# A change to a kernel

A Trainium2 kernel in raw Bass. Each change is traced through the code before it is run; then its result is given, and at the end why.

## The inputs

From the reference program:

~~~python
kernel_name = 'mk_flamingo_gated_d1_seqx_r4_1c551d'
~~~

The reference program's inputs, by name, type and shape:

~~~text
x: float32 [32, 128, 256]
ctx_768: float32 [32, 128, 192]
g_xattn: float32 [1]
g_ffn: float32 [1]
L0_xattn_Wq: float32 [256, 1024]
L0_xattn_Wk: float32 [192, 1024]
L0_xattn_Wv: float32 [192, 1024]
L0_xattn_Wo: float32 [1024, 256]
L0_xattn_bo: float32 [256]
L0_ffn_gate_w: float32 [8, 256]
L0_ffn_fc1_w: float32 [8, 1024, 256]
L0_ffn_fc1_b: float32 [8, 1, 1024]
L0_ffn_fc2_w: float32 [8, 1024, 256]
L0_ffn_fc2_b: float32 [8, 1, 256]
~~~

## The kernel

This version passes the check below. Parts that the changes do not touch are left out, as marked.

~~~python
import concourse.bass as bass
from concourse import mybir
from contextlib import ExitStack
P = 128
B, S, D, DE = 32, 128, 256, 192
HEADS, DH = 16, 64
INNER = HEADS * DH
E, H = 8, 1024
N = B * S
CAP = 2 * ((N + E - 1) // E)
EPS = 1e-5
SCALE = 1.0 / 8.0
GB = 4
NG = B // GB
TOK = GB * S
NP = HEADS // 2
DK = D // P
HALF = INNER // 2
R2 = DE - P
HK = H // P
EH = CAP // P
W = D + 2
BIG = 65536.0
V_AHEAD = 2
ROUND_UP = (20480 - 18464) // 4
# ... lines 26 to 31 stand in the diff
    def mark(self, ins):
        ins.then_inc(self.sem, 1)
        self.n += 1
        return self.n
    def after(self, n=None):
        self.eng.wait_ge(self.sem, self.base + (self.n if n is None else n))
    def enter(self, base):
        self.base, self.n = base, 0
STEPS = NG * NP
# ... lines 41 to 49 left out
def gated_block(nc, x, ctxT, g_x, g_f, wq, wk, wv, wo, bo, gateT, fc1T, fc1b, fc2, fc2b, out):
    f32 = mybir.dt.float32
    disp = nc.dram_tensor("disp", [E * CAP, W], f32, kind="Internal").ap()
# ... lines 53 to 55 left out
    with ExitStack() as keep:
        def sem(name):
            return keep.enter_context(nc.semaphore(name))
        fixed = keep.enter_context(nc.sbuf_tensor("fixed", [P, W + 2], f32))
        blank, tanh_g = fixed[:, 0:W], fixed[:, W:W + 2]
        taken = keep.enter_context(nc.sbuf_tensor("taken", [P, 2, 2, E], f32))
        ident = keep.enter_context(nc.sbuf_tensor("ident", [P, P], f32))
        first = keep.enter_context(nc.sbuf_tensor("first", [P, E, EH], f32))
        keep.enter_context(nc.sbuf_tensor("round_up", [P, ROUND_UP], f32))
        w1_raw = keep.enter_context(nc.sbuf_tensor("w1_raw", [P, DK, H], f32))
        w2_raw = keep.enter_context(nc.sbuf_tensor("w2_raw", [P, HK, D], f32))
        w1_split = [keep.enter_context(nc.sbuf_tensor(f"w1_split{n}", [P, DK, H], mybir.dt.float32r)) for n in range(2)]
        w2_split = [keep.enter_context(nc.sbuf_tensor(f"w2_split{n}", [P, HK, D], mybir.dt.float32r)) for n in range(2)]
        s_e0_lo = sem("e0_lo")
# ... lines 70 to 81 left out
def attention(nc, ctx, block, sem, x_v, out_v, disp, ctxT, g_x, g_f, wq, wk, wv, wo, bo, gateT, fc1T, fc2, shared):
    f32, f32r, i32, u32 = mybir.dt.float32, mybir.dt.float32r, mybir.dt.int32, mybir.dt.uint32
    ALU, ACT, AX = mybir.AluOpType, mybir.ActivationFunctionType, mybir.AxisListType.X
    def sb(name, shape, dt=f32):
        return ctx.enter_context(nc.sbuf_tensor(name, shape, dt))
    s_e0_lo, first, blank, taken, tanh_g, ident, w1_raw, w2_raw, w1_split, w2_split = shared
    (wq_h, wq_l), (wo_h, wo_l) = w1_split, w2_split
# ... lines 89 to 95 left out
    c_raw = sb("c_raw", [P, 2, TOK])
    work = sb("work", [P, 2 * 1024])
    probs = [work[:, 0:1024].rearrange("p (s k) -> p s k", s=8), sb("probs_odd", [P, 2 * GB, P])]
    xn2T = work[:, 1024:2048].rearrange("p (k t) -> p k t", k=DK)
    rows = sb("rows", [P, 3, GB, D])
    xn, xr, x1 = (rows[:, n] for n in range(3))
    flat_rows = rows.rearrange("p a b d -> p a (b d)")
    q_sb, k_sb = sb("q_sb", [P, TOK]), [sb(f"k_sb{par}", [P, TOK]) for par in range(2)]
    pT = sb("pT", [P, 2, TOK])
    sb("line_up", [P, LINE_UP])
    aT_h, aT_l = sb("aT_h", [P, NP, TOK], f32r), sb("aT_l", [P, NP, TOK], f32r)
# ... lines 107 to 112 stand in the diff
    gate_sb = sb("gate_sb", [P, DK, E])
    stats1, mv1, rstd1 = sb("stats1", [P, GB, 6]), sb("mv1", [P, GB, 2]), sb("rstd1", [P, GB])
    stats2, mv2, rstd2 = sb("stats2", [P, GB, 6]), sb("mv2", [P, GB, 2]), sb("rstd2", [P, GB])
    var1, var2, mhalf = sb("var1", [P, GB]), sb("var2", [P, GB]), sb("mhalf", [P, GB])
    shift1 = sb("shift1", [P, GB])
    negmax = sb("negmax", [P, 2, 8])
# ... lines 119 to 131 stand in the diff
    def ps(name):
        return ctx.enter_context(nc.psum_tensor(name, [P, TOK], f32))
    key_bank, value_bank, query_bank, out_bank = ps("key_bank"), ps("value_bank"), ps("query_bank"), ps("out_bank")
    score = [ps("score0"), ps("score1")]
    probT = [ps("probT0"), ps("probT1")]
    (
        s_consts, s_wo_in, s_c_in, s_x_in, s_xr_in, s_small_in, s_w_hi,
        s_w_lo, s_tanh, s_bias_o, s_blank, s_q_ready, s_k_ready, s_v_ready, s_s_ready, s_pt_ready,
        s_av_ready, s_o_ready, s_xt_ready, s_lg_ready, s_pr_ready, s_packed, s_f_ready, s_at_hi,
        s_f_hi, s_q_done, s_k_done, s_v_done, s_pt_done0, s_pt_done1, s_at_split, s_f_split, s_negmax,
        s_exp, s_p_ready, s_o_done, s_xa_done, s_xb_done, s_lg_done, s_pr_done, s_first_done, s_stats1,
        s_rstd1, s_xn_ready, s_stats2, s_rstd2, s_xn2_ready, s_mask_ready, s_gdiff, s_gexp,
        s_slot_ready, s_blank_out, s_disp, s_disp_done, s_c_ready, s_xr_ready, s_x1_out, s_w_rest,
        s_dve_self, s_pool_self, s_dve_gate, s_pool_gate, s_e0_in, s_c0_hi, s_e0_hi, s_gc_ready, s_gc_done,
        s_shift, s_before, s_lt_ready, s_lt_done,
    ) = (sem("a_" + name) for name in (
        "consts", "wo_in", "c_in", "x_in", "xr_in", "small_in", "w_hi",
        "w_lo", "tanh", "bias_o", "blank", "q_ready", "k_ready", "v_ready", "s_ready", "pt_ready",
        "av_ready", "o_ready", "xt_ready", "lg_ready", "pr_ready", "packed", "f_ready", "at_hi",
        "f_hi", "q_done", "k_done", "v_done", "pt_done0", "pt_done1", "at_split", "f_split", "negmax",
        "exp", "p_ready", "o_done", "xa_done", "xb_done", "lg_done", "pr_done", "first_done", "stats1",
        "rstd1", "xn_ready", "stats2", "rstd2", "xn2_ready", "mask_ready", "gdiff", "gexp",
        "slot_ready", "blank_out", "disp", "disp_done", "c_ready", "xr_ready", "x1_out", "w_rest",
        "dve_self", "pool_self", "dve_gate", "pool_gate", "e0_in", "c0_hi", "e0_hi", "gc_ready", "gc_done",
        "shift", "before", "lt_ready", "lt_done",
    ))
    s_wv_in, s_wq_in, s_wk_in = ([sem(f"a_{n}_in{half}") for half in range(2)] for n in ("wv", "wq", "wk"))
    def misc_done(kind, g):
        return {
            "O0": (s_o_done, 2 * g - 1), "O1": (s_o_done, 2 * g), "XA": (s_xa_done, g), "XB": (s_xb_done, g),
            "LT": (s_lt_done, g), "LX": (s_lg_done, g), "PR": (s_pr_done, g), "GC": (s_gc_done, 1),
            "FA": (s_f_split, 2 * g + 3), "FB": (s_f_split, 2 * g + 4),
        }[kind]
    def query_bank_free(u):
# ... lines 166 to 172 stand in the diff
    def _(sp):
        def load_x(g, dst, done_sem):
            sp.dma_start(rows[:, dst], x_v[:, bass.ds(g * GB, GB), :]).then_inc(done_sem, 16)
        def load_ctx(g):
            cols = bass.ds(g * TOK, TOK)
            sp.dma_start(c_raw[:, 0, :], ctxT[0:P, cols]).then_inc(s_c_in, 16)
            sp.dma_start(c_raw[0:R2, 1, :], ctxT[P:DE, cols]).then_inc(s_c_in, 16)
            sp.dma_start(c_raw[R2:P, 1, :], ctxT[P:DE, cols]).then_inc(s_c_in, 16)
# ... lines 181 to 187 left out
        for half in range(2):
            cols = slice(half * HALF, (half + 1) * HALF)
            load_kv(wv, wv_raw[half], half, s_wv_in[half])
            sp.dma_start(w1_raw[:, :, cols], wq[:, cols].rearrange("(k p) n -> p k n", p=P)).then_inc(s_wq_in[half], 16)
            load_kv(wk, wk_raw[half], half, s_wk_in[half])
        for k, (src, n) in enumerate(((g_x, 0), (g_f, 1))):
            sp.dma_start(tanh_g[:, n:n + 1], src.rearrange("(o n) -> o n", o=1).to_broadcast([P, 1])).then_inc(s_small_in, 16)
# ... lines 195 to 197 left out
        def iteration(g, nxt, has_prev):
# ... lines 199 to 201 left out
            if g < NG - 2:
                sp.wait_ge(s_c_ready, g + 2)
# ... lines 204 to 209 left out
        def store(g, whole):
            sp.wait_ge(s_stats2, whole)
            sp.dma_start(out_v[:, bass.ds(g * GB, GB), :], x1).then_inc(s_x1_out, 16)
        sp.wait_ge(s_c_ready, 1)
# ... lines 214 to 216 left out
        sp.dma_start(disp.rearrange("(t p) w -> p t w", p=P),
                     blank[:, :].unsqueeze(1).to_broadcast([P, E * CAP // P, W])).then_inc(s_blank_out, 16)
        sp.wait_ge(s_w_lo, 2)
        sp.wait_ge(s_w_rest, 4)
        load_expert(sp, fc1T, fc2, 0, w1_raw, w2_raw, s_e0_in)
        iteration(1, 2, True)
        for g in range(2, NG - 1):
            iteration(g, g + 1, True)
# ... lines 225 to 231 stand in the diff
        sp.wait_ge(s_c_in, 48 * NG)
    @block.gpsimd
    def _(pool):
        me = Steps(pool, s_pool_self)
        me.mark(nc.gpsimd.memset(ident[:, :], 0.0))
        me.mark(nc.gpsimd.memset(tri[:, :], 1.0))
# ... lines 238 to 245 stand in the diff
                                pattern=[[-1, P]], channel_multiplier=1)
        nc.gpsimd.affine_select(out=tri[:, :], in_=tri[:, :], compare_op=ALU.is_gt, fill=0.0, base=0,
                                pattern=[[1, P]], channel_multiplier=-1)
        nc.gpsimd.affine_select(out=lower_half[:, :], in_=lower_half[:, :], compare_op=ALU.is_ge, fill=1.0, base=R2 - 1,
# ... lines 250 to 255 left out
        nc.gpsimd.memset(blank[:, D + 1:W], 0.0).then_inc(s_blank, 1)
# ... lines 257 to 259 left out
        pool.sem_inc(s_consts, 1)
        def copy(out_, in_):
            return nc.gpsimd.tensor_scalar(out_, in_, 1.0, 0.0, ALU.mult, ALU.add)
        def rstd(var_mv, var, r, ready, value, out_sem, b=slice(0, GB)):
            pool.wait_ge(ready, value)
            pass_gate(pool, s_pool_gate)
            me.mark(nc.gpsimd.tensor_scalar(var[:, b], var_mv[:, b, 1], EPS, None, ALU.add))
            me.after()
            nc.gpsimd.tensor_tensor(r[:, b], var[:, b], mhalf[:, b], ALU.pow).then_inc(out_sem, 1)
# ... lines 269 to 284 left out
        def split(pieces):
# ... lines 286 to 294 left out
            pool.sem_inc(s_w_rest, 1)
        cols, whole = slice(HALF, INNER), slice(0, P)
# ... lines 297 to 304 left out
        split([(wo_h[:, j, :], wo_l[:, j, :], w2_raw[:, j, :], whole) for j in range(NP)])
        def add_bias(g):
            pool.wait_ge(s_xr_in, 16 * g)
            pool.wait_ge(s_bias_o, 1)
# ... lines 309 to 336 stand in the diff
            else:
                pool.wait_ge(s_disp, 16 * 2 * GB * g)
            pool.sem_inc(s_disp_done, 1)
# ... lines 340 to 349 stand in the diff
            else:
                split_ctx(1)
            if g < NG - 2:
                pool.wait_ge(s_k_ready, NP * (g + 1))
                split_ctx(g + 2)
            if g == 0:
# ... lines 356 to 366 stand in the diff
            iteration(g, g > 0, g < NG - 1)
        finish()
    @block.tensor
    def _(pe):
        mm = nc.tensor.matmul
        pe.wait_ge(s_consts, 1)
        def query(u):
            c = slice((u % NP) * P, (u % NP + 1) * P)
            pe.wait_ge(*query_bank_free(u))
            if u % NP == 0:
                pe.wait_ge(s_f_split, 2 * (u // NP) + 2)
# ... lines 378 to 385 left out
            last.then_inc(s_q_ready, 1)
# ... lines 387 to 427 left out
        def transpose_probs(w):
            for hh in range(2):
                pe.wait_ge(s_p_ready, 2 * w + hh + 1)
                pe.wait_ge((s_pt_done0, s_pt_done1)[hh], w)
                for b in range(GB):
                    last = nc.tensor.transpose(probT[hh][:, b * P:(b + 1) * P], probs[w % 2][:, hh * GB + b, :], ident[:, :])
                last.then_inc(s_pt_ready, 1)
        def weigh_values(w):
            g, j = divmod(w, NP)
            bank = attended_bank(w)
            pe.wait_ge(s_v_done, NP * g + GB * (j // GB + 1))
            pe.wait_ge(s_pt_done0, w + 1)
            pe.wait_ge(s_pt_done1, w + 1)
            for b in range(GB):
                for hh in range(2):
                    cols = slice((j % 4) * P + hh * DH, (j % 4) * P + (hh + 1) * DH)
                    last = mm(bank[hh * DH:(hh + 1) * DH, b * P:(b + 1) * P], v_sb[:, j // 4, b, cols],
                              pT[:, hh, b * P:(b + 1) * P], start=True, stop=True)
            last.then_inc(s_av_ready, 1)
        def scores(u):
            pe.wait_ge(s_q_done, u + 1)
            pe.wait_ge(s_k_done, u + 1)
            pe.wait_ge(s_exp, 2 * u)
# ... lines 451 to 456 left out
        def project_out(bank, g, b0):
            pe.wait_ge(s_w_rest, 4)
            pe.wait_ge(s_at_split, 8 * g - 1)
            for i in range(2):
                o, t = bank[:, i * D:(i + 1) * D], slice((b0 + i) * P, (b0 + i + 1) * P)
                for j in range(NP):
                    if i == 0 and j == NP - 1:
                        pe.wait_ge(s_at_split, 8 * g)
                    mm(o, aT_h[:, j, t], wo_h[:, j, :], start=(j == 0), stop=False)
# ... lines 466 to 471 stand in the diff
            elif kind in ("XA", "XB"):
                pe.wait_ge(s_o_done, 2 * g)
                k = 0 if kind == "XA" else 1
                for b in range(GB):
                    last = nc.tensor.transpose(bank[:, b * P:(b + 1) * P], x1[:, b, k * P:(k + 1) * P], ident[:, :])
                last.then_inc(s_xt_ready, 1)
            elif kind == "LT":
                pe.wait_ge(s_xa_done, g)
                pe.wait_ge(s_xb_done, g)
                for k in range(DK):
                    for b in range(GB):
                        last = mm(bank[QUAD * b:QUAD * b + E, 0:P], gate_sb[:, k, :], xn2T[:, k, b * P:(b + 1) * P],
                                  start=(k == 0), stop=(k == DK - 1))
                last.then_inc(s_lt_ready, 1)
            elif kind == "LX":
                pe.wait_ge(s_lt_done, g)
                nc.tensor.transpose(bank[:, 0:P], logitsT[:, :], ident[:, :]).then_inc(s_lg_ready, 1)
            elif kind == "GC":
                pe.wait_ge(s_small_in, 64)
# ... lines 491 to 501 stand in the diff
                front(bank, 0 if kind == "FA" else 1)
        keep_warm(nc, key_bank, ident[:, :], ident[:, :], 24)
        pe.wait_ge(s_xn_ready, 1)
        front(query_bank, 0)
        front(out_bank, 1)
        keep_warm(nc, score[0], ident[:, :], ident[:, :], 6)
        pe.wait_ge(s_w_lo, 1)
        for i, bank in ((0, value_bank), (1, key_bank)):
            values_main(bank, i)
            values_rest(bank, i)
        def step(u):
# ... lines 513 to 516 left out
            if u == 0:
                keys_main(0)
                keys_rest(0)
                pe.wait_ge(s_v_done, 1)
# ... lines 521 to 539 left out
            if w >= 0:
                if kinds[1:]:
                    pe.wait_ge(*misc_done(kinds[1], u // NP))
                else:
                    pe.wait_ge(s_at_split, w)
                weigh_values(w)
        def wait_warm(count):
            keep_warm(nc, probT[1], wk_h[:, 0:P], wk_h[:, 0:TOK], count)
        def finish():
            def project_pairs(pairs, batches):
                for j in pairs:
                    pe.wait_ge(s_at_split, STEPS - NP + j + 1)
                    for b in batches:
                        o, t = last_bank(b)[:, 0:D], slice(b * P, (b + 1) * P)
                        mm(o, aT_h[:, j, t], wo_h[:, j, :], start=(j == 0), stop=False)
                        mm(o, aT_h[:, j, t], wo_l[:, j, :], start=False, stop=False)
# ... lines 556 to 576 stand in the diff
                    for b in range(2):
# ... lines 578 to 592 stand in the diff
    @block.scalar
    def _(act):
        def high(out_, in_, scale=1.0):
            return nc.scalar.activation(out_, in_, ACT.Copy, scale=scale)
        act.wait_ge(s_c_in, 48)
        high(c_h[0][:, :], c_raw[:, 0, :])
        high(c_t[0][:, :], c_raw[:, 1, :]).then_inc(s_c0_hi, 1)
        act.wait_ge(s_shift, 1)
# ... lines 601 to 605 left out
        high(wv_d[:, 0:HALF], wv_raw[0][:, HALF:INNER]).then_inc(s_w_hi, 1)
        for k in range(DK):
            act.wait_ge(s_f_ready, k + 1)
            high(xT_h[:, k, :], (query_bank, out_bank)[k][:, :]).then_inc(s_f_hi, 1)
        act.wait_ge(s_wq_in[0], 16)
        high(wq_h[:, :, 0:HALF], w1_raw[:, :, 0:HALF]).then_inc(s_w_hi, 1)
        act.wait_ge(s_wk_in[0], 48)
        high(wk_h[:, 0:HALF], wk_raw[0][:, 0:HALF])
        high(wk_d[:, 0:HALF], wk_raw[0][:, HALF:INNER]).then_inc(s_w_hi, 1)
        for b, bank in enumerate((value_bank, key_bank)):
# ... lines 616 to 633 left out
        def values_out(i):
            g, n = divmod(i, NP)
            act.wait_ge(s_v_ready, i + 1)
            if g > 0 and n % GB == 0:
                act.wait_ge(s_av_ready, NP * (g - 1) + GB * (n // GB + 1))
            high(v_sb[:, n // GB, n % GB, :], value_bank[:, :]).then_inc(s_v_done, 1)
        def step(u):
# ... lines 641 to 647 left out
            act.wait_ge(s_q_ready, u + 1)
            high(q_sb[:, :], query_bank[:, :], SCALE).then_inc(s_q_done, 1)
            if "XA" in kinds:
                act.wait_ge(s_xt_ready, 2 * g - 1)
                high(xn2T[:, 0, :], query_bank[:, :]).then_inc(s_xa_done, 1)
            if "LT" in kinds:
                act.wait_ge(s_lt_ready, g)
# ... lines 655 to 661 stand in the diff
                    high(xT_h[:, k, :], (query_bank, out_bank)[k][:, :]).then_inc(s_f_hi, 1)
            if u == 0:
                keys_out(0)
            if u + 1 < STEPS:
# ... lines 666 to 670 left out
        def finish():
# ... lines 672 to 677 left out
            for k in range(DK):
                high(wq_h[:, k, :], w1_raw[:, k, :]).then_inc(s_e0_hi, 1)
            for half in range(2):
# ... lines 681 to 690 stand in the diff
    @block.vector
    def _(dve):
        me = Steps(dve, s_dve_self)
        V = nc.vector
        def low(out_, full, high_):
            return V.tensor_tensor(out_, full, high_.bitcast(f32), ALU.subtract)
        def row_stats(src, st, batches):
            for b in batches:
                last = me.mark(V.bn_stats(st[:, b, :], src[:, b, :]))
            return last
        def stats(src, st, mv, out_sem):
            whole_stats(row_stats(src, st, range(GB)), st, mv, out_sem)
        def whole_stats(n, st, mv, out_sem, batches=range(GB)):
            me.after(n)
            pass_gate(dve, s_dve_gate)
            for b in batches:
                last = V.bn_aggr(mv[:, b, :], st[:, b, :])
            last.then_inc(out_sem, 1)
        def normalise(dst, src, mv, r, out_sem, batches=range(GB)):
            for b in batches:
                last = V.tensor_scalar(dst[:, b, :], src[:, b, :], mv[:, b, 0:1], r[:, b:b + 1], ALU.subtract, ALU.mult)
            last.then_inc(out_sem, 1)
# ... lines 713 to 715 left out
        V.scalar_tensor_tensor(out=shift1[:, :], in0=mv1[:, :, 0], scalar=-1.0, in1=rstd1[:, :], op0=ALU.mult,
                               op1=ALU.mult).then_inc(s_shift, 1)
        def low_kv(raw, l, h, d, e, r):
            low(l[:, 0:HALF], raw[:, 0:HALF], h[:, 0:HALF])
            low(e[r, 0:HALF], raw[r, HALF:INNER], d[r, 0:HALF]).then_inc(s_w_lo, 1)
        dve.wait_ge(s_w_hi, 1)
        low_kv(wv_raw[0], wv_l, wv_h, wv_d, wv_e, slice(R2, P))
        for k in range(DK):
            dve.wait_ge(s_f_hi, k + 1)
            low(xT_l[:, k, :], (query_bank, out_bank)[k][:, :], xT_h[:, k, :]).then_inc(s_f_split, 1)
        dve.wait_ge(s_w_hi, 2)
# ... lines 727 to 778 stand in the diff
        def maxima(w):
            for hh in range(2):
# ... lines 781 to 788 left out
        def scale_probs(w, hh):
            c = slice(hh * GB, (hh + 1) * GB)
            dve.wait_ge(s_exp, 2 * w + 1 + hh)
            n = me.mark(V.reciprocal(rsum[:, c], sums[:, w % 2, c]))
            me.after(n)
            V.tensor_tensor(probs[w % 2][:, c, :], probs[w % 2][:, c, :],
                            rsum[:, c].unsqueeze(2).to_broadcast([P, GB, P]), ALU.mult).then_inc(s_p_ready, 1)
# ... lines 796 to 806 left out
        def step(u):
# ... lines 808 to 827 left out
            if u == 4:
                dve.wait_ge(s_tanh, 1)
                V.tensor_scalar(bias_o[:, :], bias_o[:, :], tanh_g[:, 0:1], None, ALU.mult).then_inc(s_bias_o, 1)
            if has_next and j == NP - 1:
                for k in range(DK):
                    dve.wait_ge(s_f_hi, 2 * g + 3 + k)
                    low(xT_l[:, k, :], (query_bank, out_bank)[k][:, :], xT_h[:, k, :]).then_inc(s_f_split, 1)
            if has_prev and j == 2:
                residual_start(g)
                residual(g, query_bank, 0)
                whole_stats(residual(g, out_bank, 1), stats2, mv2, s_stats2)
# ... lines 839 to 854 stand in the diff
                    last = V.scalar_tensor_tensor(out=gate_sb[:, k, :], in0=query_bank[:, 0:E], scalar=-1.0 / D, in1=gate_sb[:, k, :],
# ... lines 856 to 864 stand in the diff
            attention_low(STEPS - 3)
            for hh in range(2):
                scale_probs(STEPS - 1, hh)
# ... lines 868 to 900 stand in the diff
            step(u)
        finish()
def experts(nc, ctx, block, sem, out_rows, disp, fc1T, fc1b, fc2, fc2b, shared):
    f32, f32r, i32, u32 = mybir.dt.float32, mybir.dt.float32r, mybir.dt.int32, mybir.dt.uint32
    ALU, ACT, AX = mybir.AluOpType, mybir.ActivationFunctionType, mybir.AxisListType.X
    def sb(name, shape, dt=f32):
        return ctx.enter_context(nc.sbuf_tensor(name, shape, dt))
    s_e0_lo, first, blank, taken, tanh_g, ident, w1_raw, w2_raw, w1_split, w2_split = shared
# ... lines 909 to 924 left out
    def ps(name):
        return ctx.enter_context(nc.psum_tensor(name, [P, TOK], f32))
# ... lines 927 to 979 left out
        for half in range(2):
# ... lines 981 to 983 left out
    def _(pool):
        def scatter(n, e, par, half):
            if half == 0 and not (isinstance(e, int) and e == 0):
                for done in scatters:
                    pool.wait_ge(done, 16 * GB * e)
            for i in range(GB):
                pool.wait_ge(s_meta, n + 1)
                pool.wait_ge(s_eo_ready, GB * n + i + 1)
                pass_gate(pool, s_pool_gate)
                pool.indirect_dma_start(
                    out=out_rows[:, :], out_offset=bass.IndirectOffsetOnAxis(
                        ap=index[half][:, i:i + 1], axis=0),
                    in_=eo[half][:, i, :], in_offset=None, bounds_check=N - 1, oob_is_err=False,
                    compute_op=ALU.add).then_inc(scatters[half], 16)
# ... lines 998 to 1008 left out
    def _(pe):
        mm = nc.tensor.matmul
# ... lines 1011 to 1045 left out
        def wait_warm(count):
            keep_warm(nc, down[0], w1_h[0][:, 0, 0:P], w1_h[0][:, 0, 0:TOK], count)
# ... lines 1048 to 1089 left out
        me = Steps(dve, s_dve_self)
        V = nc.vector
# ... lines 1092 to 1166 left out
~~~

## The check

Each version is built for the chip and then run in the instruction-level simulator with its race detector on. The run must end, and the outputs must be finite and agree with the reference within bounds. A version can fail by a data race, a semaphore race, a deadlock, NaN or inf, wrong values, a read of memory that it has not written, or a refusal by the build. The simulator fills memory that was never written with NaN and refuses most reads of bytes that still belong to an earlier tile. The race detector takes semaphore waits and drains, with what follows from them, as order. Queue order serves between TensorE's matmuls and transposes, except in the row-tile case below; on another engine it does not order a compute instruction's write after an earlier compute instruction's read, whatever the distance. It also counts as data races, when nothing orders them, two engines on one PSUM bank and 32-partition quadrant, reads included; two matmuls from different row tiles of one tiling mode into one bank and quadrant; and two Pool instructions in which different Q7 cores both read or both write the same 16 partitions, the cores being counted from each operand's start partition. A wait on an engine's compute instruction covers its earlier compute instructions. Most reads of SBUF or PSUM bytes last written under another tensor's name are refused, padding included.

## Change 1, to the kernel above

~~~diff
--- before.py
+++ after.py
@@ -26,6 +26,15 @@
 LINE_UP = 64 // 4
 def pass_gate(eng, sem):
     eng.sem_inc(sem, 1)
+class Route:
+    def __init__(self, sb, tag, nb, u32):
+        self.nb = nb
+        self.logits, self.top, self.topi = sb(f"logits{tag}", [P, nb, E]), sb(f"top{tag}", [P, nb, E]), sb(f"topi{tag}", [P, nb, E], u32)
+        self.choice, self.gdiff = sb(f"choice{tag}", [P, 2, nb]), sb(f"gdiff{tag}", [P, nb])
+        self.mask, self.before = sb(f"mask{tag}", [P, 2, nb + 1, E]), sb(f"before{tag}", [P, 2, nb + 1, E])
+        self.place, self.loc = sb(f"place{tag}", [P, 3, nb, E]), sb(f"loc{tag}", [P, 3, nb])
+        self.late, self.slot = sb(f"late{tag}", [P, 2, nb]), sb(f"slot{tag}", [P, 2, nb])
+        self.slots = sb(f"slots{tag}", [P, 2, nb], u32)
 class Steps:
     def __init__(self, eng, sem):
         self.eng, self.sem, self.base, self.n = eng, sem, 0, 0
@@ -107,6 +116,7 @@
     packed = sb("packed", [P, GB, W])
     xn2 = packed[:, :, 0:D]
     flat_packed = packed.rearrange("p b w -> p (b w)")
+    packed_last = [c_raw.rearrange("p a t -> p (a t)")[:, 0:2 * W].rearrange("p (b w) -> p b w", b=2), packed[:, 0:2, :]]
     wv_raw, wk_raw = [work[:, 0:INNER], flat_rows[:, 1]], [flat_rows[:, 2], flat_packed[:, 0:INNER]]
     tri, ones, iota = (sb(n, [P, P]) for n in ("tri", "ones", "iota"))
     bias_o = sb("bias_o", [P, D])
@@ -119,13 +129,9 @@
     sums = sb("sums", [P, 2, 8])
     rsum = sb("rsum", [P, 8])
     logitsT = sb("logitsT", [P, P])
-    logits, top, topi = sb("logits", [P, GB, E]), sb("top", [P, GB, E]), sb("topi", [P, GB, E], u32)
-    choice = sb("choice", [P, 2, GB])
-    mask, before = sb("mask", [P, 2, GB + 1, E]), sb("before", [P, 2, GB + 1, E])
+    route = Route(sb, "", GB, u32)
+    halves = [Route(sb, f"_half{h}", GB // 2, u32) for h in range(2)]
     pair_sum = sb("pair_sum", [P, 2, E])
-    gdiff = sb("gdiff", [P, GB])
-    place, loc, late, slot = sb("place", [P, 3, GB, E]), sb("loc", [P, 3, GB]), sb("late", [P, 2, GB]), sb("slot", [P, 2, GB])
-    slots = sb("slots", [P, 2, GB], u32)
     token = sb("token", [P, GB])
     rank = sb("rank", [P, E, EH])
     lower_half = sb("lower_half", [P, 1])
@@ -166,7 +172,7 @@
         kinds = misc_of(u - 1) if u else []
         return misc_done(kinds[0], (u - 1) // NP) if kinds else (s_q_done, u)
     def last_bank(b):
-        return (query_bank, score[0], value_bank, score[1])[b]
+        return (query_bank, value_bank, score[0], score[1])[b]
     def attended_bank(w):
         return key_bank if w == STEPS - 1 else out_bank
     @block.sync
@@ -225,7 +231,7 @@
         iteration(NG - 1, None, True)
         sp.wait_ge(s_o_done, 2 * NG - 2)
         load_x(NG - 1, 1, s_xr_in)
-        store(NG - 1, NG)
+        store(NG - 1, NG + 1)
         sp.wait_ge(s_x1_out, 16 * NG)
         sp.wait_ge(s_disp_done, NG + 1)
         sp.wait_ge(s_x_in, 16 * NG)
@@ -238,8 +244,9 @@
         nc.gpsimd.memset(ones[:, :], 1.0)
         nc.gpsimd.memset(lower_half[:, :], 0.0)
         nc.gpsimd.memset(mhalf[:, :], -0.5)
-        nc.gpsimd.memset(mask[:, :, :, :], 0.0)
-        nc.gpsimd.memset(before[:, :, :, :], 0.0)
+        for r in (route, *halves):
+            nc.gpsimd.memset(r.mask[:, :, :, :], 0.0)
+            nc.gpsimd.memset(r.before[:, :, :, :], 0.0)
         me.mark(nc.gpsimd.memset(taken[:, :, :, :], 0.0))
         me.after()
         nc.gpsimd.affine_select(out=ident[:, :], in_=ident[:, :], compare_op=ALU.not_equal, fill=1.0, base=0,
@@ -309,28 +316,35 @@
             for b in range(GB):
                 last = nc.gpsimd.tensor_tensor(xr[:, b, :], xr[:, b, :], bias_o[:, :], ALU.add)
             last.then_inc(s_xr_ready, 1)
-        def dispatch(g):
-            pool.wait_ge(s_disp_done, g)
+        def next_tokens():
             pass_gate(pool, s_pool_gate)
             me.mark(nc.gpsimd.tensor_scalar(token[:, :], token[:, :], float(TOK), None, ALU.add))
             me.after()
             pass_gate(pool, s_pool_gate)
+        def row_ready(n):
+            pool.wait_ge(s_xn2_ready, n)
+            pool.wait_ge(s_gexp, n)
+            pool.wait_ge(s_slot_ready, n)
+            pool.wait_ge(s_packed, n)
+            pass_gate(pool, s_pool_gate)
+        def scatter(slots, rows_, j, b):
+            pool.indirect_dma_start(
+                out=disp[:, :], out_offset=bass.IndirectOffsetOnAxis(ap=slots[:, j, b:b + 1], axis=0),
+                in_=rows_[:, b, :], in_offset=None, bounds_check=E * CAP - 1, oob_is_err=False).then_inc(s_disp, 16)
+        def prepare(g):
+            pool.wait_ge(s_disp_done, g)
+            next_tokens()
             copy(packed[:, :, D], token[:, :]).then_inc(s_packed, 1)
-            pool.wait_ge(s_xn2_ready, g)
-            pool.wait_ge(s_gexp, g)
-            pool.wait_ge(s_slot_ready, g)
-            pool.wait_ge(s_packed, g)
-            if g < NG - 1:
-                pool.wait_ge(s_q_ready, NP * (g + 1) + 3)
-            pass_gate(pool, s_pool_gate)
+            row_ready(g)
+        def scatter_alone(g, j):
+            for b in range(GB):
+                pool.wait_ge(s_disp, 16 * (2 * GB * (g - 1) + GB * j + b))
+                scatter(route.slots, packed, j, b)
+        def scatter_last_but_one(g):
             for j in range(2):
-                if j == 1 and g == NG - 1:
-                    pool.wait_ge(s_disp, 16 * GB * (2 * g - 1))
+                pool.wait_ge(s_disp, 16 * (2 * GB * (g - 1) + GB * j))
                 for b in range(GB):
-                    pool.indirect_dma_start(
-                        out=disp[:, :], out_offset=bass.IndirectOffsetOnAxis(ap=slots[:, j, b:b + 1], axis=0),
-                        in_=packed[:, b, :], in_offset=None,
-                        bounds_check=E * CAP - 1, oob_is_err=False).then_inc(s_disp, 16)
+                    scatter(route.slots, packed, j, b)
         def dispatched(g):
             if isinstance(g, int) and g == 0:
                 pool.wait_ge(s_blank_out, 16)
@@ -340,10 +354,13 @@
         def iteration(g, has_prev, has_next):
             if has_prev:
                 add_bias(g)
+            if g > 1:
+                prepare(g - 1)
+                scatter_alone(g - 1, 0)
             if has_next:
                 rstd(mv1, var1, rstd1, s_stats1, g + 2, s_rstd1)
             if g > 1:
-                dispatch(g - 1)
+                scatter_alone(g - 1, 1)
                 dispatched(g - 1)
             if has_prev:
                 rstd(mv2, var2, rstd2, s_stats2, g, s_rstd2)
@@ -356,11 +373,20 @@
                 dispatched(0)
             if g == NG - 1:
                 add_bias(NG)
-                dispatch(g)
-                dispatched(g)
+                prepare(g)
+                scatter_last_but_one(g)
         def finish():
-            rstd(mv2, var2, rstd2, s_stats2, NG, s_rstd2)
-            dispatch(NG)
+            next_tokens()
+            copy(packed_last[0][:, :, D], token[:, 0:2]).then_inc(s_packed, 1)
+            rstd(mv2, var2, rstd2, s_stats2, NG, s_rstd2, slice(0, 2))
+            dispatched(NG - 1)
+            copy(packed_last[1][:, :, D], token[:, 2:4]).then_inc(s_packed, 1)
+            rstd(mv2, var2, rstd2, s_stats2, NG + 1, s_rstd2, slice(2, 4))
+            for h in range(2):
+                row_ready(NG + h)
+                for j in range(2):
+                    for b in range(2):
+                        scatter(halves[h].slots, packed_last[h], j, b)
             dispatched(NG)
         pool.wait_ge(s_consts, 1)
         for g in range(NG):
@@ -466,6 +492,12 @@
                     mm(o, aT_h[:, j, t], wo_l[:, j, :], start=False, stop=False)
                     last = mm(o, aT_l[:, j, t], wo_h[:, j, :], start=False, stop=(j == NP - 1))
             last.then_inc(s_o_ready, 1)
+        def ranks(bank, r, n):
+            o = bank[:, 0:2 * (r.nb + 1) * E]
+            pe.wait_ge(s_mask_ready, n)
+            mm(o, tri[:, :], r.mask[:, :, :, :].rearrange("p j b e -> p (j b e)"), start=True, stop=False)
+            pe.wait_ge(s_before, n)
+            mm(o, ones[:, :], r.before[:, :, :, :].rearrange("p j b e -> p (j b e)"), start=False, stop=True).then_inc(s_pr_ready, 1)
         def misc(kind, bank, g):
             if kind in ("O0", "O1"):
                 project_out(bank, g, 0 if kind == "O0" else 2)
@@ -491,11 +523,7 @@
                 mm(bank[:, 0:E], ones[:, :], gate_sb[:, 0, :], start=True, stop=False)
                 mm(bank[:, 0:E], ones[:, :], gate_sb[:, 1, :], start=False, stop=True).then_inc(s_gc_ready, 1)
             elif kind == "PR":
-                pe.wait_ge(s_mask_ready, g)
-                mm(bank[:, 0:2 * (GB + 1) * E], tri[:, :], mask[:, :, :, :].rearrange("p j b e -> p (j b e)"), start=True, stop=False)
-                pe.wait_ge(s_before, g)
-                mm(bank[:, 0:2 * (GB + 1) * E], ones[:, :], before[:, :, :, :].rearrange("p j b e -> p (j b e)"), start=False,
-                   stop=True).then_inc(s_pr_ready, 1)
+                ranks(bank, route, g)
             else:
                 if kind == "FA":
                     pe.wait_ge(s_xn_ready, g + 2)
@@ -556,21 +584,7 @@
                         last = mm(o, aT_l[:, j, t], wo_h[:, j, :], start=False, stop=(j == NP - 1))
                         if j == NP - 1 and b % 2 == 1:
                             last.then_inc(s_o_ready, 1)
-            transpose_probs(STEPS - 2)
-            pe.wait_ge(s_v_done, STEPS)
-            project_pairs((0, 1), (0, 2))
-            pe.wait_ge(s_at_split, STEPS - 2)
-            weigh_values(STEPS - 2)
-            project_pairs((2, 3, 4), (0, 2))
-            transpose_probs(STEPS - 1)
-            pe.wait_ge(s_exp, 16 * NG)
-            project_pairs((0, 1, 2, 3), (1, 3))
-            weigh_values(STEPS - 1)
-            project_pairs((5,), (0, 2))
-            project_pairs((4, 5), (1, 3))
-            project_pairs((6, 7), (0, 1))
-            project_pairs((6, 7), (2, 3))
-            for half in range(2):
+            def transpose_x1(half):
                 pe.wait_ge(s_o_done, 2 * NG - 1 + half)
                 pe.wait_ge((s_pt_done0, s_pt_done1)[half], 8 * NG)
                 for k in range(DK):
@@ -578,15 +592,38 @@
                         last = nc.tensor.transpose(probT[half][:, (2 * k + b) * P:(2 * k + b + 1) * P],
                                                    x1[:, 2 * half + b, k * P:(k + 1) * P], ident[:, :])
                 last.then_inc(s_xt_ready, 1)
-            for half in range(2):
+            def logits_half(half):
                 pe.wait_ge(s_xa_done, NG + half)
-                for b in range(2):
+                for b in (2 * half, 2 * half + 1):
                     for k in range(DK):
-                        last = mm(out_bank[:, (2 * half + b) * E:(2 * half + b + 1) * E], xn2T[:, k, (2 * half + b) * P:(2 * half + b + 1) * P],
-                                  gate_sb[:, k, :], start=(k == 0), stop=(k == DK - 1))
+                        last = mm(out_bank[:, b * E:(b + 1) * E], xn2T[:, k, b * P:(b + 1) * P], gate_sb[:, k, :],
+                                  start=(k == 0), stop=(k == DK - 1))
                 last.then_inc(s_lg_ready, 1)
-            misc("PR", key_bank, NG)
-            wait_warm(72)
+            early, late = (0, 1), (2, 3)
+            transpose_probs(STEPS - 2)
+            pe.wait_ge(s_v_done, STEPS)
+            project_pairs((0, 1), early)
+            pe.wait_ge(s_at_split, STEPS - 2)
+            weigh_values(STEPS - 2)
+            project_pairs((2, 3, 4, 5), early)
+            transpose_probs(STEPS - 1)
+            project_pairs((6,), early)
+            pe.wait_ge(s_exp, 16 * NG)
+            project_pairs((0,), late)
+            weigh_values(STEPS - 1)
+            project_pairs((1, 2), late)
+            project_pairs((7,), early)
+            project_pairs((3, 4), late)
+            transpose_x1(0)
+            project_pairs((5, 6), late)
+            logits_half(0)
+            project_pairs((7,), late)
+            ranks(key_bank, halves[0], NG)
+            transpose_x1(1)
+            logits_half(1)
+            pe.wait_ge(s_pr_done, NG)
+            ranks(key_bank, halves[1], NG + 1)
+            wait_warm(60)
         for u in range(STEPS):
             step(u)
         finish()
@@ -655,7 +692,8 @@
                 high(logitsT[:, :], query_bank[:, 0:P]).then_inc(s_lt_done, 1)
             if "PR" in kinds:
                 act.wait_ge(s_gdiff, g)
-                nc.scalar.activation(packed[:, :, D + 1], gdiff[:, :], ACT.Exp).then_inc(s_gexp, 1)
+                act.wait_ge(s_disp_done, g)
+                nc.scalar.activation(packed[:, :, D + 1], route.gdiff[:, :], ACT.Exp).then_inc(s_gexp, 1)
             if "FA" in kinds:
                 for k in range(DK):
                     act.wait_ge(s_f_ready, 2 * g + 3 + k)
@@ -681,10 +719,11 @@
                 act.wait_ge(s_xt_ready, 2 * (NG - 1) + 1 + half)
                 high(xn2T[:, :, half * 2 * P:(half + 1) * 2 * P],
                      probT[half][:, :].rearrange("p (k t) -> p k t", k=DK)).then_inc(s_xa_done, 1)
-            act.wait_ge(s_o_ready, 2 * NG)
-            high(wo_h[:, :, :], w2_raw[:, :, :]).then_inc(s_e0_hi, 1)
-            act.wait_ge(s_gdiff, NG)
-            nc.scalar.activation(packed[:, :, D + 1], gdiff[:, :], ACT.Exp).then_inc(s_gexp, 1)
+                if half == 1:
+                    act.wait_ge(s_o_ready, 2 * NG)
+                    high(wo_h[:, :, :], w2_raw[:, :, :]).then_inc(s_e0_hi, 1)
+                act.wait_ge(s_gdiff, NG + half)
+                nc.scalar.activation(packed_last[half][:, :, D + 1], halves[half].gdiff[:, :], ACT.Exp).then_inc(s_gexp, 1)
         for u in range(STEPS):
             step(u)
         finish()
@@ -727,52 +766,60 @@
         low(wq_l[:, :, 0:HALF], w1_raw[:, :, 0:HALF], wq_h[:, :, 0:HALF]).then_inc(s_w_lo, 1)
         dve.wait_ge(s_w_hi, 3)
         low_kv(wk_raw[0], wk_l, wk_h, wk_d, wk_e, slice(0, R2))
-        def route_masks(g):
+        def route_masks(r, n, bank_logits):
+            dve.wait_ge(s_lg_ready, n)
+            V.tensor_copy(r.logits[:, :, :], bank_logits).then_inc(s_lg_done, 1)
+            dve.wait_ge(s_lg_done, n)
             pass_gate(dve, s_dve_gate)
-            for b in range(GB):
-                n = me.mark(V.max(top[:, b, :], logits[:, b, :]))
-            me.after(n)
-            n = me.mark(V.tensor_tensor(gdiff[:, :], top[:, :, 1], top[:, :, 0], ALU.subtract))
-            for b in range(GB):
-                n = me.mark(V.max_index(topi[:, b, :], top[:, b, :], logits[:, b, :]))
-            me.after(n)
-            n = me.mark(V.tensor_copy(choice[:, :, :], topi[:, :, 0:2].rearrange("p b j -> p j b")))
-            me.after(n)
-            V.tensor_tensor(mask[:, :, 0:GB, :], iota[:, 0:E].unsqueeze(1).unsqueeze(1).to_broadcast([P, 2, GB, E]),
-                            choice[:, :, :].unsqueeze(3).to_broadcast([P, 2, GB, E]), ALU.is_equal).then_inc(s_mask_ready, 1)
-            V.tensor_scalar(slot[:, 0, :], choice[:, 0, :], float(CAP), None, ALU.mult)
-            V.tensor_scalar(slot[:, 1, :], choice[:, 1, :], float(CAP), float(CAP - 1), ALU.mult, ALU.add)
-            dve.wait_ge(s_mask_ready, g)
-            n = me.mark(V.tensor_tensor(before[:, :, 2, :], mask[:, :, 0, :], mask[:, :, 1, :], ALU.add))
-            n = me.mark(V.tensor_tensor(pair_sum[:, :, :], mask[:, :, 2, :], mask[:, :, 3, :], ALU.add))
-            V.tensor_copy(before[:, :, 1, :], mask[:, :, 0, :])
-            me.after(n)
-            V.tensor_tensor(before[:, :, 3, :], before[:, :, 2, :], mask[:, :, 2, :], ALU.add)
-            V.tensor_tensor(before[:, :, GB, :], before[:, :, 2, :], pair_sum[:, :, :], ALU.add).then_inc(s_before, 1)
-        def gate_logits(g):
-            dve.wait_ge(s_rstd2, g)
-            V.tensor_tensor(gdiff[:, :], gdiff[:, :], rstd2[:, :], ALU.mult).then_inc(s_gdiff, 1)
-        def route_counts(g, bank):
-            dve.wait_ge(s_pr_ready, g)
-            pr = bank[:, 0:2 * (GB + 1) * E].rearrange("p (j b e) -> p j b e", j=2, b=GB + 1)
-            V.tensor_tensor(place[:, 0:2], pr[:, :, 0:GB, :], taken[:, (g + 1) % 2].unsqueeze(2).to_broadcast([P, 2, GB, E]), ALU.add)
-            V.tensor_tensor(taken[:, g % 2], pr[:, :, GB, :], taken[:, (g + 1) % 2], ALU.add).then_inc(s_pr_done, 1)
-        def route_slots(g):
-            dve.wait_ge(s_pr_done, g)
-            n = me.mark(V.tensor_tensor(place[:, 0:2], place[:, 0:2], mask[:, :, 0:GB, :], ALU.mult))
-            n = me.mark(V.tensor_tensor(place[:, 2], mask[:, 1, 0:GB, :], taken[:, g % 2, 0, :].unsqueeze(1).to_broadcast([P, GB, E]),
-                                        ALU.mult))
-            me.after(n)
-            n = me.mark(V.tensor_reduce(loc[:, :, :], place[:, :, :, :], axis=AX, op=ALU.add))
-            me.after(n)
-            n = me.mark(V.tensor_tensor(loc[:, 2, :], loc[:, 2, :], loc[:, 1, :], ALU.add))
-            n = me.mark(V.tensor_tensor(slot[:, 0, :], slot[:, 0, :], loc[:, 0, :], ALU.add))
-            n = me.mark(V.tensor_tensor(slot[:, 1, :], slot[:, 1, :], loc[:, 1, :], ALU.subtract))
-            me.after(n)
-            n = me.mark(V.tensor_scalar(late[:, :, :], loc[:, 0:3:2, :], float(CAP), BIG, ALU.is_ge, ALU.mult))
-            me.after(n)
-            dve.wait_ge(s_disp_done, g)
-            V.tensor_tensor(slots[:, :, :], slot[:, :, :], late[:, :, :], ALU.add).then_inc(s_slot_ready, 1)
+            for b in range(r.nb):
+                i = me.mark(V.max(r.top[:, b, :], r.logits[:, b, :]))
+            me.after(i)
+            i = me.mark(V.tensor_tensor(r.gdiff[:, :], r.top[:, :, 1], r.top[:, :, 0], ALU.subtract))
+            for b in range(r.nb):
+                i = me.mark(V.max_index(r.topi[:, b, :], r.top[:, b, :], r.logits[:, b, :]))
+            me.after(i)
+            i = me.mark(V.tensor_copy(r.choice[:, :, :], r.topi[:, :, 0:2].rearrange("p b j -> p j b")))
+            me.after(i)
+            V.tensor_tensor(r.mask[:, :, 0:r.nb, :], iota[:, 0:E].unsqueeze(1).unsqueeze(1).to_broadcast([P, 2, r.nb, E]),
+                            r.choice[:, :, :].unsqueeze(3).to_broadcast([P, 2, r.nb, E]), ALU.is_equal).then_inc(s_mask_ready, 1)
+            V.tensor_scalar(r.slot[:, 0, :], r.choice[:, 0, :], float(CAP), None, ALU.mult)
+            V.tensor_scalar(r.slot[:, 1, :], r.choice[:, 1, :], float(CAP), float(CAP - 1), ALU.mult, ALU.add)
+            dve.wait_ge(s_mask_ready, n)
+            V.tensor_copy(r.before[:, :, 1, :], r.mask[:, :, 0, :])
+            i = me.mark(V.tensor_tensor(r.before[:, :, 2, :], r.mask[:, :, 0, :], r.mask[:, :, 1, :], ALU.add))
+            if r.nb == GB:
+                i = me.mark(V.tensor_tensor(pair_sum[:, :, :], r.mask[:, :, 2, :], r.mask[:, :, 3, :], ALU.add))
+                me.after(i)
+                V.tensor_tensor(r.before[:, :, 3, :], r.before[:, :, 2, :], r.mask[:, :, 2, :], ALU.add)
+                i = me.mark(V.tensor_tensor(r.before[:, :, GB, :], r.before[:, :, 2, :], pair_sum[:, :, :], ALU.add))
+            me.after(i)
+            dve.sem_inc(s_before, 1)
+        def gate_logits(r, n, batches):
+            dve.wait_ge(s_rstd2, n)
+            V.tensor_tensor(r.gdiff[:, :], r.gdiff[:, :], rstd2[:, batches], ALU.mult).then_inc(s_gdiff, 1)
+        def route_counts(r, n, bank):
+            dve.wait_ge(s_pr_ready, n)
+            pr = bank[:, 0:2 * (r.nb + 1) * E].rearrange("p (j b e) -> p j b e", j=2, b=r.nb + 1)
+            V.tensor_tensor(r.place[:, 0:2], pr[:, :, 0:r.nb, :], taken[:, (n + 1) % 2].unsqueeze(2).to_broadcast([P, 2, r.nb, E]),
+                            ALU.add)
+            V.tensor_tensor(taken[:, n % 2], pr[:, :, r.nb, :], taken[:, (n + 1) % 2], ALU.add).then_inc(s_pr_done, 1)
+        def route_slots(r, n, landed):
+            dve.wait_ge(s_pr_done, n)
+            i = me.mark(V.tensor_tensor(r.place[:, 0:2], r.place[:, 0:2], r.mask[:, :, 0:r.nb, :], ALU.mult))
+            i = me.mark(V.tensor_tensor(r.place[:, 2], r.mask[:, 1, 0:r.nb, :],
+                                        taken[:, n % 2, 0, :].unsqueeze(1).to_broadcast([P, r.nb, E]), ALU.mult))
+            me.after(i)
+            i = me.mark(V.tensor_reduce(r.loc[:, :, :], r.place[:, :, :, :], axis=AX, op=ALU.add))
+            me.after(i)
+            i = me.mark(V.tensor_tensor(r.loc[:, 2, :], r.loc[:, 2, :], r.loc[:, 1, :], ALU.add))
+            i = me.mark(V.tensor_tensor(r.slot[:, 0, :], r.slot[:, 0, :], r.loc[:, 0, :], ALU.add))
+            i = me.mark(V.tensor_tensor(r.slot[:, 1, :], r.slot[:, 1, :], r.loc[:, 1, :], ALU.subtract))
+            me.after(i)
+            i = me.mark(V.tensor_scalar(r.late[:, :, :], r.loc[:, 0:3:2, :], float(CAP), BIG, ALU.is_ge, ALU.mult))
+            me.after(i)
+            if landed:
+                dve.wait_ge(s_disp_done, landed)
+            V.tensor_tensor(r.slots[:, :, :], r.slot[:, :, :], r.late[:, :, :], ALU.add).then_inc(s_slot_ready, 1)
         def attention_low(w):
             dve.wait_ge(s_at_hi, w + 1)
             low(aT_l[:, w % NP, :], attended_bank(w)[:, :], aT_h[:, w % NP, :]).then_inc(s_at_split, 1)
@@ -839,16 +886,9 @@
             if has_prev and j == 3:
                 dve.wait_ge(s_xt_ready, 2 * g)
                 V.tensor_copy(xn2T[:, 1, :], out_bank[:, :]).then_inc(s_xb_done, 1)
-                dve.wait_ge(s_rstd2, g)
-                dve.wait_ge(s_disp_done, g)
-                normalise(xn2, x1, mv2, rstd2, s_xn2_ready)
             if has_prev and j == 5:
-                dve.wait_ge(s_lg_ready, g)
-                V.tensor_copy(logits[:, :, :], query_bank[:, 0:P].rearrange("p (b c) -> p b c", b=GB)[:, :, 0:E]).then_inc(
-                    s_lg_done, 1)
-                dve.wait_ge(s_lg_done, g)
-                route_masks(g)
-                gate_logits(g)
+                route_masks(route, g, query_bank[:, 0:P].rearrange("p (b c) -> p b c", b=GB)[:, :, 0:E])
+                gate_logits(route, g, slice(0, GB))
             if g == 0 and j == 5:
                 dve.wait_ge(s_gc_ready, 1)
                 for k in range(DK):
@@ -856,9 +896,11 @@
                                                   op0=ALU.mult, op1=ALU.add)
                 last.then_inc(s_gc_done, 1)
             if has_prev and j == 6:
-                route_counts(g, query_bank)
+                route_counts(route, g, query_bank)
+                dve.wait_ge(s_disp_done, g)
+                normalise(xn2, x1, mv2, rstd2, s_xn2_ready)
             if has_prev and j == 7:
-                route_slots(g)
+                route_slots(route, g, g)
         def finish():
             maxima(STEPS - 1)
             probs_out(STEPS - 2)
@@ -868,33 +910,48 @@
             attention_low(STEPS - 2)
             probs_out(STEPS - 1)
             attention_low(STEPS - 1)
-            for k in range(DK):
-                dve.wait_ge(s_e0_hi, k + 1)
-                last = low(wq_l[:, k, :], w1_raw[:, k, :], wq_h[:, k, :])
-            last.then_inc(s_e0_lo, 1)
             residual_start(NG)
-            for half in range(2):
+            def residual_half(half):
                 dve.wait_ge(s_o_ready, 2 * NG - 1 + half)
                 for b in (2 * half, 2 * half + 1):
                     last = V.scalar_tensor_tensor(out=x1[:, b, :], in0=last_bank(b)[:, 0:D], scalar=tanh_g[:, 0:1], in1=xr[:, b, :],
                                                   op0=ALU.mult, op1=ALU.add)
                 last.then_inc(s_o_done, 1)
+            def stats_half(half):
+                both = (2 * half, 2 * half + 1)
                 dve.wait_ge(s_o_done, 2 * NG - 1 + half)
-                n = row_stats(x1, stats2, ((0,), (1, 2, 3))[half])
-            whole_stats(n, stats2, mv2, s_stats2)
-            dve.wait_ge(s_lg_ready, NG + 1)
-            V.tensor_copy(logits[:, :, :], out_bank[:, 0:GB * E].rearrange("p (b e) -> p b e", b=GB)).then_inc(s_lg_done, 1)
-            dve.wait_ge(s_lg_done, NG)
-            route_masks(NG)
-            gate_logits(NG)
-            dve.wait_ge(s_disp_done, NG)
-            normalise(xn2, x1, mv2, rstd2, s_xn2_ready)
-            route_counts(NG, key_bank)
-            route_slots(NG)
+                whole_stats(row_stats(x1, stats2, both), stats2, mv2, s_stats2, both)
+            def choose_half(half):
+                both = slice(2 * half, 2 * half + 2)
+                route_masks(halves[half], NG + half, out_bank[:, 2 * half * E:(2 * half + 2) * E].rearrange("p (b e) -> p b e", b=2))
+                if half == 0:
+                    dve.wait_ge(s_c_ready, NG)
+                else:
+                    dve.wait_ge(s_disp_done, NG)
+                gate_logits(halves[half], NG + half, both)
+                for i, b in enumerate((2 * half, 2 * half + 1)):
+                    last = V.tensor_scalar(packed_last[half][:, i, 0:D], x1[:, b, :], mv2[:, b, 0:1], rstd2[:, b:b + 1],
+                                           ALU.subtract, ALU.mult)
+                last.then_inc(s_xn2_ready, 1)
+            def first_low(k):
+                dve.wait_ge(s_e0_hi, k + 1)
+                return low(wq_l[:, k, :], w1_raw[:, k, :], wq_h[:, k, :])
+            residual_half(0)
+            first_low(0)
+            stats_half(0)
+            choose_half(0)
+            residual_half(1)
+            stats_half(1)
+            route_counts(halves[0], NG, key_bank)
+            route_slots(halves[0], NG, 0)
+            choose_half(1)
+            route_counts(halves[1], NG + 1, key_bank)
+            route_slots(halves[1], NG + 1, 0)
             V.tensor_tensor(first[:, :, :], rank[:, :, :],
-                            taken[:, NG % 2, 0, :].unsqueeze(2).to_broadcast([P, E, EH]), ALU.is_lt).then_inc(s_first_done, 1)
+                            taken[:, (NG + 1) % 2, 0, :].unsqueeze(2).to_broadcast([P, E, EH]), ALU.is_lt).then_inc(s_first_done, 1)
+            dve.wait_ge(s_disp_done, NG + 1)
+            first_low(1).then_inc(s_e0_lo, 1)
             dve.wait_ge(s_e0_hi, 3)
-            dve.wait_ge(s_disp_done, NG + 1)
             low(wo_l[:, :, :], w2_raw[:, :, :], wo_h[:, :, :]).then_inc(s_e0_lo, 1)
             dve.wait_ge(s_first_done, 1)
         for u in range(STEPS):
~~~

### Trace

1. Hunks in order.
   - `Route` bundles the routing tiles: one of nb=4, two of nb=2.
   - `packed_last` is a view of c_raw (516 of 1024 floats) plus packed[:, 0:2].
   - `last_bank` swaps value_bank and score[0].
   - SP stores the last x1 at s_stats2 ≥ 9.
   - Pool zeroes three mask/before sets. `dispatch` is split into prepare and scatters, and the last group goes out in halves.
   - PE gains `ranks`, `transpose_x1`, `logits_half` and a new finish order.
   - ACT's exp also waits on s_disp_done, and the halves get their own exp.
   - DVE routing takes a Route, normalise moves from j==3 to j==6, and finish runs by halves.

2. Names and operands. `Route` calls `sb(name, shape, dt)`, which takes three arguments; P and E are module names. Each half adds 16+16+16+4+2+48+48+48+6+4+4+4 = 216 floats, 864 bytes. That growth is small and the total cannot be formed. Mask row nb and before row 0 are read by `ranks` without a later write; the Pool memset loop over `(route, *halves)` fills them before s_consts.

3. `before` for nb=2. Row 1 is mask 0 and row 2 is mask 0 + mask 1, which is the total. `me.after(i)` waits for the row 2 instruction, which also covers the earlier unmarked copy; then `dve.sem_inc(s_before, 1)`. For nb=4, the last marked add covers row 3. Both are complete at the increment.

4. Does moving normalise from j==3 drop an order that route_masks at j==5 used? It writes route.gdiff, which ACT's exp of g-1 read. DVE first waits `s_lg_ready` g. PE's LX waits `s_lt_done` g, which ACT increments after that exp in its own stream. The read is covered. The old slots are protected by `landed` = g, and packed by s_disp_done g in both DVE and ACT.

5. Can ACT's new `act.wait_ge(s_disp_done, g)` hang? For g=3, Pool iteration 3 does prepare(2), scatter_alone(2,0), rstd1 at s_stats1 ≥ 5, scatter_alone(2,1), then dispatched(2). The earlier DVE j==3 waited for rstd2 g, which Pool gives after rstd1, so stats1 came before j==3. Slot_ready 2 comes from the preceding group's j==7. No cycle appears.

6. s_disp counts. scatter_alone(1,0) waits 0, 16, 32, 48, and j=1 waits 64 to 112. scatter_last_but_one(7) waits 768, then 832. dispatched(7) waits 896. The halves issue eight DMAs, and dispatched(8) waits 1024. All counts match, and s_disp_done ends at 9 for `NG + 1`.

7. Finish order. PE `project_pairs((7,), early)` raises s_o_ready to 15 at b=1. DVE residual_half(0) raises s_o_done to 15, so transpose_x1(0) passes. ACT raises xa_done to 8, logits_half(0) raises lg_ready to 8, and choose_half(0) runs. rstd2 at 8 comes from Pool after s_stats2 8, before its dispatched(7). PE finishes pair 7 late without waiting on ranks, so residual_half(1) gets s_o_ready 16. ACT half 0 needs gdiff 8 only. No hang.

8. Banks. Does logits_half(1) write out_bank while DVE copies half 0 from it? The copy precedes residual_half(1) on DVE. transpose_x1(1) waits s_o_done 16, and logits_half(1) waits for what follows from it. Ranks of half 1 writes key_bank after `s_pr_done` NG, so DVE has read half 0. wait_warm writes probT[1] after xa_done 9. Early uses query_bank and value_bank, the same pair as the old (0, 2). These hold.

9. c_raw reuse. DVE writes packed_last[0] after `s_c_ready` NG. ACT's exp follows gdiff 8, which follows that wait. Pool's token copy follows a `me.after()`, which covers its earlier instructions; the splits themselves are left out. packed[:, 0:2] is reused only after s_disp_done 8. The bytes lie under the same tensor names.

10. taken. n=8 reads taken[1] and writes taken[0]; n=9 reads taken[0] and writes taken[1]; `first` reads taken[(NG+1)%2], which is taken[1]. That agrees. Any use of taken in the experts is left out.

11. e0 splits. first_low(0) needs e0_hi 1, first_low(1) needs 2, wo needs 3. s_e0_lo still gets two increments, and wo_h is overwritten after s_o_ready 16.

12. Are the scatters of one group disjoint in disp? CAP is 1024 and there are 8192 choices over 8 experts, a mean of 1024, so experts do fill. First choices fill from slot 0, second choices from slot 1023 down. `place[:, 2]` multiplies by `taken[:, n % 2, 0, :]`, the first count including the current chunk. A second choice is dropped when that count plus its position reaches CAP. So inside one chunk j=0 and j=1 never meet. Across chunks a later first choice may overwrite an earlier second choice, and needs the earlier DMA landed.

13. Groups 1 to 7 keep that order: the next prepare waits s_disp_done, and the scatters wait s_disp. Now the halves: n=8 tests seconds against firsts through half 0 only. Example: 505 firsts and 510 seconds after half 0 for one expert. The last seconds sit at slots 514 and up (1023-509). Half 1 brings about 32 firsts at 505 to 536, which include 514 onward, written by half 0 j=1 as about 32 seconds (514 to 545).

14. What orders half 0 j=1 before half 1 j=0? The lines between are `row_ready(NG + h)`: s_xn2_ready, s_gexp, s_slot_ready, s_packed. None is raised by a scatter's completion. `scatter` carries no s_disp wait, and the next one is dispatched(NG), after all eight. The Trainium skill's DMA page says two DMAs on one queue or engine are not ordered and that the completion semaphore is the order to use. So two writes to one disp row stand unordered.

15. Does the data reach it? An expert must have a load near 1024 at the end of half 0, within about 32 either way. With eight experts around that mean this is likely but not certain. Previously the whole last group had one count after the group, so its j=0 and j=1 could not meet.

16. Weighing. Counts, banks, reuse and waits close. The one open place is the unordered writes into disp by half 0's second choices and half 1's first choices, possible on every schedule once an expert fills there. If the loads miss that window, or the detector does not resolve the indirect rows, the version would run through. The forecast is a DRAM data race on disp in finish.

Verdict before the run: it fails with a data race (chance of passing: 45 in 100).

### Result

The version failed with a data race.

~~~text
RaceCondition: Single-core race (core 0)
WRITE(disp) without proper synchronization with prior op WRITE(disp) that updates a_disp to 960, but this WRITE only waited on a_disp >= 896. Both are SDMA packets (numbered per (queue, engine) ring, over the whole run, in the order their producers registered them): prior is packet #59 on SWDGE queue 0 (qPoolDynamic) engine 15; current is packet #61 on SWDGE queue 0 (qPoolDynamic) engine 0: different SDMA engines of one queue, and nothing but a waited semaphore orders packets across engines. Remedy: wait the earlier DMA's semaphore before issuing the later one, or keep every packet of one dest [cut]
Prior Instruction I-780 :  PL DMACopy out=[dt.float32@disp_set:[[258, 8192], [1, 258]]] in=[dt.float32@c_raw_set+258:[[1024, 128], [1, 258]], dt.uint32@slots_half0_set+3:[[4, 128], [1, 1]], R[Pool_val_8191_778]] queue=qPoolDynamic mode=Copy oob_is_err=False cce_op=AluOpType.bypass single_packet=False ant_dge_precooked=False  update:S[a_disp]+=16
Current Instruction I-791 :  PL DMACopy out=[dt.float32@disp_set:[[258, 8192], [1, 258]]] in=[dt.float32@packed_set+258:[[1032, 128], [1, 258]], dt.uint32@slots_half1_set+1:[[4, 128], [1, 1]], R[Pool_val_8191_789]] queue=qPoolDynamic mode=Copy oob_is_err=False cce_op=AluOpType.bypass single_packet=False ant_dge_precooked=False  update:S[a_disp]+=16
~~~

## Trying a fix

Steps 13 and 14 found this. Prior I-780 is half 0's last second-choice scatter (slots_half0 column 3), raising a_disp to 960; current I-791 is half 1's first-choice scatter (slots_half1 column 1), covered only to 896 by dispatched(7). It must wait for 960.

~~~diff
--- before.py
+++ after.py
@@ -385,4 +385,5 @@
             for h in range(2):
                 row_ready(NG + h)
+                pool.wait_ge(s_disp, 16 * (2 * GB * (NG - 1) + GB * h))
                 for j in range(2):
                     for b in range(2):
~~~

The wait is 896 for h=0, already met, and 960 for h=1, which counts exactly the four DMAs of half 0. Later increments are issued after that wait, so the count is safe, and no cycle arises because those DMAs wait on nothing. Inside one half the two choices stay disjoint by the late test. What remains is a fault in left-out expert lines or wrong values that the race hid; that risk is modest. Chance of passing: 85 in 100.

The patched version passed the check.

The pass confirms that a wait for 960 between the halves closes the race. It was not run on a chip. The patch cures the fault: 960 is reached only when all of half 0's scatters have landed. It gives up their overlap with half 1's scatters, including those of half 1's second choices, which displace nothing. "It must wait for 960" holds for the shared `s_disp`; a semaphore for the seconds alone would also serve.

## Why change 1 failed

The rule, which the race message and the Trainium skill's DMA page both give: sharing one queue does not order two DMAs across engines; wait for the earlier DMA's completion semaphore before issuing the later one. Before the change the whole last group used one count, so its two choices were disjoint, and group NG-1 had landed through `s_disp_done`. A chip can be harmed where a row is shared: a displaced second choice may land last while `first` counts the slot as a first choice (not run).

The trace in hindsight. Steps 12 to 14 decided it and hold. Step 15 is right that a collision needs "a load near 1024 at the end of half 0", but errs in "eight experts around that mean": 3840 tokens are then routed, 7680 choices, so the mean is 960. The window of about 32 either side of 1024 lies above it, and a collision needs an expert above average. The result settles that doubt, and step 16's: an expert did reach the window, and the detector does resolve indirect rows. Steps 9 and 10 rested partly on left-out lines (the splits, any use of `taken` in the experts); the patched version keeps those places unchanged, and it passed.

To carry over. When one group of indirect scatters is cut into parts with a running count, check whether a later part's rows can displace rows of an earlier part, and whether a completion wait on the earlier scatters stands between them.
